# A change to a kernel

A Trainium2 kernel in raw Bass. Each change is traced through the code before it is run; then its result is given, and at the end why.

## The inputs

From the reference program:

~~~python
kernel_name = 'mk_gnn_resnorm_d1_gnn_r8_658456'
_drawn_inputs = setup_inputs
def setup_inputs(seed: int=0):
    np.random.seed(seed)
    _w = jnp.asarray
    def _rec_inputs():
        import jax
        import jax.numpy as jnp
        _gk = jax.random.key(seed)
        x = -0.0005121 + 1.001 * jax.random.normal(jax.random.fold_in(_gk, 1), (12500, 64), jnp.float32)
        src = jax.random.randint(jax.random.fold_in(_gk, 2), (400000,), 0, 12500, jnp.int32)
        dst = jnp.minimum((12500 * jax.random.uniform(jax.random.fold_in(_gk, 3), (400000,)) ** 2.0).astype(jnp.int32), 99999)
        _o = jnp.argsort(dst, stable=True)
        src = src[_o]
        dst = dst[_o]
        edge_attr_64 = -9.77346e-05 + 0.999888 * jax.random.normal(jax.random.fold_in(_gk, 12), (400000, 64), jnp.float32)
        return (x, src, dst, edge_attr_64)
    x, src, dst, edge_attr_64 = _rec_inputs()
    def _L0_gnn_setup():
        import jax, jax.numpy as jnp
        import numpy as np
        N_NODES = 6250
        N_EDGES = 100000
        NDIM_IN = 64
        EDIM = 64
        NDIM_OUT = 64
        key = jax.random.key(seed)
        ks = jax.random.split(key, 8)
        def xav(k, shape):
            fan_in, fan_out = (shape[0], shape[-1])
            std = np.sqrt(2.0) * np.sqrt(2.0 / (fan_in + fan_out))
            return jax.random.normal(k, shape, dtype=jnp.float32) * std
        return {'nfeats': jax.random.normal(ks[0], (N_NODES, NDIM_IN), dtype=jnp.float32), 'efeats': jax.random.normal(ks[1], (N_EDGES, EDIM), dtype=jnp.float32), 'W_ne': xav(ks[2], (NDIM_IN + EDIM, NDIM_OUT)), 'W_attn': xav(ks[3], (2 * NDIM_IN + EDIM, 1)), 'b_attn': jnp.zeros((1,), dtype=jnp.float32), 'W_out': xav(ks[4], (NDIM_IN + NDIM_OUT, NDIM_OUT)), 'src': jax.random.randint(ks[5], (N_EDGES,), 0, N_NODES, dtype=jnp.int64 if jax.config.jax_enable_x64 else jnp.int32), 'dst': jax.random.randint(ks[6], (N_EDGES,), 0, N_NODES, dtype=jnp.int64 if jax.config.jax_enable_x64 else jnp.int32)}
    _L0_gnn_all = _L0_gnn_setup()
    _L0_gnn_in = {k: v for k, v in _L0_gnn_all.items() if k in ('W_ne', 'W_attn', 'b_attn', 'W_out')}
    del _L0_gnn_all
    return {'x': x, 'src': src, 'dst': dst, 'edge_attr_64': edge_attr_64, 'L0_gnn_W_ne': _L0_gnn_in['W_ne'], 'L0_gnn_W_attn': _L0_gnn_in['W_attn'], 'L0_gnn_b_attn': _L0_gnn_in['b_attn'], 'L0_gnn_W_out': _L0_gnn_in['W_out']}
def setup_inputs(seed=0):
    import zlib
    import numpy as np
    out = dict(_drawn_inputs(seed))
    spreads = {}
    factors = {}
    for name, (base, spread) in spreads.items():
        noise = np.random.default_rng([zlib.crc32(name.encode()), seed]).standard_normal(out[name].shape)
        drawn = base * np.exp(spread * noise) if base else spread * noise
        out[name] = jnp.asarray(drawn.astype(out[name].dtype))
    for name, factor in factors.items():
        out[name] = (out[name] * factor).astype(out[name].dtype)
    return out
~~~

## The kernel

This version passes the check below. Parts that the changes do not touch are left out, as marked.

~~~python
from contextlib import ExitStack
import concourse.bass as bass
from concourse import mybir
F32 = mybir.dt.float32
I32 = mybir.dt.int32
U32 = mybir.dt.uint32
ALU = mybir.AluOpType
ACT = mybir.ActivationFunctionType
AX = mybir.AxisListType.X
AXY = mybir.AxisListType.XY
P = 128
J = 8
ST = P * J
RING = 10
LAG = 2
LEAD = 3
AHEAD = 3
F = 64
XW = F + 1
LEADIN = 15
EF_AT = 529
ONE_PAST = EF_AT + 8 * F
SLOT = 1056
AW = 2 * XW
SLOPE = 0.01
EPS = 1e-5
FAR = 2.0 ** 48
UNSEEN = 1e24
KEEP = 1e30
TINY = 1e-30
CB = 14
BACK = 6
WIDE = 28
def graph_attention(nc, x, src, dst, ef, w_ne, w_att, b_att, w_out, out):
    N, E = x.shape[0], src.shape[0]
    NB = -(-N // P)
    NL = N - (NB - 1) * P
    NT = -(-E // ST)
    JL = (E - (NT - 1) * ST) // P
    TURNS = (NT - 1) // RING
    PAIRS = NB // 2
    YT = YS = 7
    TC = -(-NT // P)
    EVENTS = (TURNS - YT) * RING // 2
    LAST = NB - BACK
    GROUP = RING // 2
    assert NT + 3 * EVENTS + GROUP + 1 <= J * 2 * F and 2 * RING + GROUP + 2 < WIDE
    assert TURNS * RING == NT - 1 and JL * P + (NT - 1) * ST == E and 4 < JL < J
    assert E >= ST and 4 < BACK <= 8 and 0 < LAST and TURNS > YT + 2
    assert YT * YS == PAIRS and 2 * PAIRS == NB and YS <= RING and YT < TURNS - 1
    chunks = [(b, min(CB, NB - b)) for b in range(0, NB, CB)]
    ctx = ExitStack()
    with ctx:
        def sb(name, shape, dt=F32):
            return ctx.enter_context(nc.sbuf_tensor(name, shape, dt))
        def ps(name, shape, dt=F32):
            return ctx.enter_context(nc.psum_tensor(name, shape, dt))
        def sem(name):
            return ctx.enter_context(nc.semaphore(name))
        bounds_i = nc.dram_tensor("bounds_i", (TC * P, 2), I32, kind="Internal").ap()
        bounds_f = nc.dram_tensor("bounds_f", (TC * P, 2), F32, kind="Internal").ap()
        scores = nc.dram_tensor("scores", (2, ST), F32, kind="Internal").ap()
# ... lines 63 to 79 left out
        acc = sb("acc", [P, (NB + 1) * AW])
        accv = acc[:, :].rearrange("p (b f) -> p b f", f=AW)
        node = sb("node", [P, NB + 1, 3])
        V = sb("V", [P, LEADIN + RING * SLOT + (J - 1) * XW + 2 * (EF_AT - J + 1) - SLOT])
# ... lines 84 to 91 left out
        turns = trip[:, :].rearrange("a (k w) -> a k w", w=WIDE)
        lowf = sb("lowf", [P, NT, 2])
        nidbias = sb("nidbias", [P, NT])
        half = sb("half", [P, NT, 2])
# ... lines 96 to 128 left out
        firsts = prod[0:1, 0:NT]
        ones = prod[0:1, NT:NT + EVENTS]
        reach = prod[0:1, NT + EVENTS:NT + 2 * EVENTS]
        order = prod[0:1, NT + 2 * EVENTS:NT + 3 * EVENTS + GROUP + 1]
# ... lines 133 to 140 left out
        psS = ps("psS", [P, ST])
        psT = ps("psT", [P, 2, 512])
        psG = ps("psG", [P, 512])
# ... lines 144 to 185 left out
        merged = sem("merged")
# ... lines 187 to 194 left out
        added = sem("added")
        rescaled = sem("rescaled")
# ... lines 197 to 199 left out
        table = sem("table")
        zs_ready = sem("zs_ready")
        z_turned = sem("z_turned")
        z_copied = sem("z_copied")
# ... lines 204 to 211 left out
        fin_q = sem("fin_q")
        std_ready = sem("std_ready")
        rs_ready = sem("rs_ready")
        scaled = sem("scaled")
        rows_out = [sem(f"rows_out{q}") for q in range(GROUP)]
# ... lines 217 to 223 left out
        def freed(s, k):
            return k + (1 if s == RING - 1 else 0)
        block = ctx.enter_context(nc.Block())
        def edge_rows(dram, t):
            return dram[bass.ds(t * ST, ST)] if not isinstance(t, int) else dram[t * ST:(t + 1) * ST]
        @block.sync
        def _(sp):
            full = NT - 1
            def load_src(t, s):
                sp.dma_start(srcs[:, s, :], edge_rows(src, t).rearrange("(p j) -> p j", j=J).bitcast(U32)).then_inc(idx_in[s], 16)
            def load_ef(t, s):
                sp.dma_start(Ve[:, s, :, :], (ef[bass.ds(t * ST, ST), :]).rearrange("(p j) f -> p j f", j=J)).then_inc(ef_in[s], 16)
            def load_dst(t, r):
                sp.dma_start(dbc[:, r, :], edge_rows(dst, t).rearrange("(a e) -> a e", a=1).broadcast_to((P, ST))).then_inc(d_in[r], 16)
            def store_scores(n, r):
                sp.wait_ge(u_done, n + 1)
                sp.dma_start(scores[r, :].rearrange("(p j) -> p j", j=J), u[:, r, :]).then_inc(u_out, 16)
            def spread_scores(n, r):
                sp.wait_ge(u_out, 16 * n + 16)
                sp.dma_start(ubc[:, r, :], scores[r:r + 1, :].broadcast_to((P, ST))).then_inc(u_in[r], 16)
# ... lines 244 to 265 left out
            sp.dma_start(turns[:, TURNS, 0:2], bounds_i[NT - 1:NT, :]).then_inc(trip_in, 16)
            sp.dma_start(lowf[:, :, :], bounds_f[0:NT, :].rearrange("t k -> (t k)").rearrange("(a b) -> a b", a=1).broadcast_to((P, NT * 2)).rearrange("p (t k) -> p t k", k=2)).then_inc(lowf_in, 16)
            for n in range(2):
                store_scores(n, n)
# ... lines 270 to 276 left out
            def step(k, s):
                t, n, r = RING * k + s, RING * k + (s - RING + LEAD), (s + LEAD) % 2
                store_scores(n, r)
                load_dst(n, r)
                spread_scores(n, r)
                if not isinstance(k, int) or s + AHEAD < RING:
                    ahead = (s + AHEAD) % RING
                    sp.wait_ge(h_in[ahead], 16 * J * (k + (1 if s + AHEAD >= RING else 0)))
                    load_src(t + AHEAD, ahead)
                sp.wait_ge(v_free[s], freed(s, k))
                load_ef(t, s)
            for s in range(AHEAD):
                sp.wait_ge(h_in[s], 16 * J)
                load_src(RING + s, s)
            blocks = [sp.alloc_register(f"block_sp{q}") for q in range(GROUP)]
            def finished(k):
                at = WIDE * (k - 2) + 2 * RING
                sp.load(blocks, trip[0:1, bass.ds(at, GROUP)] if not isinstance(k, int) else trip[0:1, at:at + GROUP])
            def store_rows(k, q):
                m = k - YT - 2
                at = sp.snap(blocks[q], min_val=0, max_val=NB - 3)
                sp.wait_ge(rows_out[q - 1], 16 * (m + 3) if q else 16 * (m + 2))
                sp.wait_ge(scaled, m + 2)
                sp.dma_start(out[bass.ds(at * P, P), :], ro[:, q, :]).then_inc(rows_out[q], 16)
            with sp.Fori(1, YT + 2) as k:
                for s in range(RING):
                    step(k, s)
            sp.wait_ge(table, 1)
            with sp.Fori(YT + 2, TURNS - 1) as k:
                finished(k)
                for s in range(RING):
                    step(k, s)
                    if 3 <= s < 3 + GROUP:
                        store_rows(k, s - 3)
            finished(TURNS - 1)
            for s in range(RING):
                if s == RING - AHEAD:
                    sp.wait_ge(h_in[0], 16 * J * TURNS)
                    sp.dma_start(srcs[:, 0, 0:JL], src[full * ST:E].rearrange("(p j) -> p j", j=JL).bitcast(U32)).then_inc(idx_in[0], 16)
                step(TURNS - 1, s)
                if 3 <= s < 3 + GROUP:
                    store_rows(TURNS - 1, s - 3)
            finished(TURNS)
            for s in range(RING - LEAD):
# ... lines 321 to 326 left out
                if s == 0:
                    sp.wait_ge(v_free[0], TURNS)
                    sp.dma_start(Ve[:, 0, 0:JL, :], ef[full * ST:E, :].rearrange("(p j) f -> p j f", j=JL)).then_inc(ef_in[0], 16)
            sp.wait_ge(u_done, full + 1)
            sp.dma_start(scores[full % 2, 0:JL * P].rearrange("(p j) -> p j", j=JL), u[:, full % 2, 0:JL]).then_inc(u_out, 16)
            sp.wait_ge(dnone_set, 1)
            sp.dma_start(dbc[:, full % 2, 0:JL * P], dst[full * ST:E].rearrange("(a e) -> a e", a=1).broadcast_to((P, JL * P))).then_inc(d_in[full % 2], 16)
            sp.dma_start(dbc[:, full % 2, JL * P:ST], dnone[:, :]).then_inc(d_in[full % 2], 16)
            spread_scores(full, full % 2)
            finished(TURNS + 1)
            for q in range(GROUP - 1):
                store_rows(TURNS + 1, q)
            for q in range(GROUP):
                sp.wait_ge(rows_out[q], 16 * (TURNS - YT) + (32 if q < GROUP - 1 else 16))
            sp.wait_ge(back_rows, 1)
            sp.dma_start(out[LAST * P:(NB - 1) * P, :].rearrange("(b p) f -> p b f", p=P), y0[:, LAST:NB - 1, :]).then_inc(out_done, 16)
            sp.dma_start(out[(NB - 1) * P:N, :], y0[0:NL, NB - 1, :]).then_inc(out_done, 16)
            sp.wait_ge(out_done, 32)
        @block.gpsimd
        def _(pool):
# ... lines 347 to 355 left out
            def gather(s, n):
                for j in range(n):
                    nc.gpsimd.indirect_dma_start(Vx[:, s, j, 1:XW], None, x[:, :],
                                                 bass.IndirectOffsetOnAxis(ap=srcs[:, s, j:j + 1], axis=0)).then_inc(h_in[s], 16)
            for s in range(RING):
                pool.wait_ge(idx_in[s], 16)
# ... lines 362 to 379 left out
        def _(act):
# ... lines 381 to 406 left out
            def y_pair(n):
                act.wait_ge(y_ready, n + 2)
                nc.scalar.copy(xsT[:, :], xT_y)
                nc.scalar.copy(y1[:, bass.ds(2 * n, 2), :].rearrange("p b f -> p (b f)"), y_out).then_inc(y_copied, 1)
            def x_pair(n):
                nc.scalar.copy(xs[:, :], xt[:, bass.ds(2 * n, 2), :].rearrange("p b f -> p (b f)")).then_inc(xs_ready, 1)
# ... lines 413 to 416 left out
            def weights_out(i):
                act.wait_ge(turned, g)
                nc.scalar.copy(pT[:, i, :], psT[:, i, :]).then_inc(pt[i], 1)
            def supertile(k, s, ahead):
                t = RING * k + s
                windows = act.snap(coming[s], min_val=1, max_val=NB)
                if ahead:
                    act.wait_ge(d_in[s % 2], 16 * (RING // 2 * k + s // 2) + 16)
                else:
                    act.wait_ge(d_in[s % 2], 16 * (t // 2) + 32)
                with act.Fori(0, windows) as w:
                    act.wait_ge(lowf_in, 16)
                    if ahead:
                        nc.scalar.activation(nbias[:, :], nidbias[:, bass.ds(t, 1)], ACT.Identity, bias=wshift[:, bass.ds(w, 1)]).then_inc(nbias_done, 1)
                    else:
                        here = act.snap(at_block, min_val=0, max_val=NB - 1)
                        nc.scalar.activation(nbias[:, :], nidlast[:, :], ACT.Identity, bias=wshift[:, bass.ds(here, 1)]).then_inc(nbias_done, 1)
                    act.wait_ge(nbias_done, g)
                    nc.scalar.activation(psS[:, :], dbc[:, s % 2, :], ACT.Square, bias=nbias[:, 0:1], scale=FAR).then_inc(sq_done, 1)
                    weights_out(0)
                    weights_out(1)
                    if not ahead:
                        act.wait_ge(z_turned, late)
                        nc.scalar.copy(zTs[:, :], zT_ps).then_inc(z_copied, 1)
                        for q in range(GROUP - 1):
                            act.wait_ge(rows_out[q], 16 * (TURNS - YT) + 32)
                        act.wait_ge(scaled, late_rows)
                        rows = act.snap(of_block, min_val=0, max_val=NB - 3)
                        act.dma_start(out[bass.ds(rows * P, P), :], ro[:, GROUP - 1, :]).then_inc(late_out, 16)
                        act.reg_add(late_rows, late_rows, 1)
                        act.reg_add(sent, sent, 16)
                    act.wait_ge(nn_done, g)
                    nc.scalar.activation(ebias[:, :], wnode[:, :], ACT.Identity, bias=nn[:, 0:1], scale=-1.0).then_inc(ebias_done, 1)
                    act.wait_ge(ebias_done, g)
                    nc.scalar.activation(psE[:, :], um[:, :], ACT.Exp, bias=ebias[:, 1:2], scale=SLOPE)
                    nc.scalar.activation(zb[:, :], um[:, :], ACT.Exp, bias=ebias[:, 0:1]).then_inc(e_done, 1)
                    act.wait_ge(rescaled, g)
                    nc.scalar.activation(alpha[:, :], half[:, bass.ds(t, 1), :].rearrange("p a k -> p (a k)"), ACT.Exp, scale=ebias[:, 2:3]).then_inc(alpha_done, 1)
                    if not ahead:
                        act.reg_add(of_block, at_block, -BACK)
                        act.reg_alu(of_block, of_block, 0, ALU.max)
                        act.reg_add(at_block, at_block, 1)
                        act.wait_ge(fin_q, late_var)
                        nc.scalar.activation(fs[:, GROUP - 1:GROUP], fv[:, GROUP - 1:GROUP], ACT.Sqrt, bias=epsv[:, 0:1], scale=1.0 / F).then_inc(std_ready, 1)
                        act.reg_add(late_var, late_var, 1)
                        act.reg_add(late, late, 1)
                    act.reg_add(g, g, 1)
            def counts(k):
                act.load(coming, trip[0:1, bass.ds(WIDE * k, 2 * RING)].rearrange("a (t k) -> a t k", k=2)[:, :, 1])
            act.wait_ge(trip_in, 32)
            act.wait_ge(node_set, 1)
            with act.Fori(0, YT) as k:
                counts(k)
                for s in range(RING):
# ... lines 471 to 473 left out
                    if s < YS:
                        y_pair(YS * k + s)
            def deviations(n, q, m):
                act.wait_ge(fin_q, n)
                nc.scalar.activation(fs[:, q:q + m], fv[:, q:q + m], ACT.Sqrt, bias=epsv[:, 0:1], scale=1.0 / F).then_inc(std_ready, 1)
                nc.scalar.activation(junk[:, :], epsv[:, :], ACT.Exp)
            act.wait_ge(table, 1)
            with act.Fori(YT, TURNS) as k:
                counts(k)
                for s in range(RING):
                    supertile(k, s, True)
                    if s % 2:
                        act.wait_ge(z_turned, GROUP * (k - YT) + s // 2 + 2)
                        nc.scalar.copy(zTs[:, :], zT_ps).then_inc(z_copied, 1)
                    if s == 1:
                        deviations(k - YT + 1, 0, GROUP)
            act.wait_ge(z_done, EVENTS + 1)
            act.wait_ge(y_ready, PAIRS + 2)
            nc.scalar.copy(y1[:, NB:NB + 2, :].rearrange("p b f -> p (b f)"), y_out).then_inc(y_copied, 1)
            deviations(TURNS - YT + 1, 0, GROUP)
            at_block, late, late_rows, late_var, of_block, sent = (act.alloc_register(n) for n in ("at_block", "late_act", "late_rows", "late_var", "of_block_act", "sent"))
            act.reg_mov(sent, 16)
            act.wait_ge(table, 1)
            act.load([at_block, coming[0]], ends[0:1, 0:2])
            act.load([of_block], trip[0:1, WIDE * (TURNS - 1) + 2 * RING + GROUP - 1:WIDE * (TURNS - 1) + 2 * RING + GROUP])
            act.reg_mov(late, EVENTS + 2)
            act.reg_mov(late_rows, TURNS - YT + 2)
            act.reg_mov(late_var, TURNS - YT + 2)
            act.wait_ge(rows_out[GROUP - 1], 16 * (TURNS - YT) + 16)
            supertile(TURNS, 0, False)
            weights_out(0)
            weights_out(1)
            act.wait_ge(scaled, late_rows)
            rows = act.snap(of_block, min_val=0, max_val=NB - 3)
            act.dma_start(out[bass.ds(rows * P, P), :], ro[:, GROUP - 1, :]).then_inc(late_out, 16)
            act.reg_add(sent, sent, 16)
            act.wait_ge(back_turned, 1)
            nc.scalar.copy(pT[:, 0, :], psT[:, 0, :])
            nc.scalar.copy(pT[:, 1, 0:(BACK - 4) * P], psT[:, 1, 0:(BACK - 4) * P]).then_inc(back_copied, 1)
            act.wait_ge(late_out, sent)
            act.wait_ge(back_var, 1)
            nc.scalar.activation(fs[:, :], fv[:, :], ACT.Sqrt, bias=epsv[:, 0:1], scale=1.0 / F).then_inc(back_std, 1)
        @block.vector
        def _(dve):
            steps = [0]
            def step(ins):
                steps[0] += 1
                ins.then_inc(dve_step, 1)
                dve.wait_ge(dve_step, steps[0])
# ... lines 523 to 541 left out
            def dot(b, n, w, dest):
                step(nc.vector.tensor_tensor(prod[:, 0:n * F].rearrange("p (b f) -> p b f", f=F), xt[:, b:b + n, 0:F],
                                             wa[:, w * F:(w + 1) * F].unsqueeze(1).broadcast_to((P, n, F)), ALU.mult))
                return nc.vector.tensor_reduce(dest, prod[:, 0:n * F].rearrange("p (b f) -> p b f", f=F), AX, ALU.add)
# ... lines 546 to 570 left out
            def edge_product(s):
                for k, rows in enumerate((Vx[:, s, :, 1:XW], Ve[:, s, :, :])):
                    last = nc.vector.tensor_tensor(prod[:, k * J * F:(k + 1) * J * F].rearrange("p (j f) -> p j f", f=F), rows,
                                                   wa_v[:, k:k + 1, :].broadcast_to((P, J, F)), ALU.mult)
                return last
            def edge_score(i):
                return nc.vector.tensor_reduce(u[:, i, :], prod[:, :].rearrange("p (k j f) -> p j k f", k=2, f=F), AXY, ALU.add)
# ... lines 578 to 620 left out
            coming_block = [dve.alloc_register(f"coming_block{i}") for i in range(RING)]
            coming_count = [dve.alloc_register(f"coming_count{i}") for i in range(RING)]
            dve.reg_mov(g, 1)
            for i in range(LAG + 1):
                dve.reg_mov(tile_of[i], 0)
                dve.reg_mov(block_of[i], 0)
            shares = psS[:, 0:2 * AW].rearrange("p (k w) -> p k w", k=2)
            def offsets():
                return (dve.snap(block_of[0], min_val=0, max_val=NB - 1), dve.snap(tile_of[2], min_val=0, max_val=NT - 1),
                        dve.snap(block_of[2], min_val=0, max_val=NB - 1), dve.snap(block_of[1], min_val=0, max_val=NB - 1))
            def weigh():
                dve.wait_ge(e_done, g)
                nc.vector.tensor_tensor(e1[:, :], zb[:, :], psE[:, :], ALU.max).then_inc(mx_done, 1)
            def share_out(tb):
                dve.wait_ge(turned, g)
                nc.vector.tensor_tensor(shares, psG[:, 0:AW].unsqueeze(1).broadcast_to((P, 2, AW)),
                                        half[:, bass.ds(tb, 1), :].rearrange("p a k -> p (a k)").unsqueeze(2).broadcast_to((P, 2, AW)), ALU.mult).then_inc(merged, 1)
            def merge(bb):
                dve.wait_ge(merged, g)
                nc.vector.tensor_tensor(accv[:, bass.ds(bb, 2), :], accv[:, bass.ds(bb, 2), :], shares, ALU.add).then_inc(added, 1)
            def rescale(bb):
                dve.wait_ge(added, g)
                nc.vector.tensor_tensor(accv[:, bass.ds(bb, 2), :], accv[:, bass.ds(bb, 2), :], alpha[:, :].unsqueeze(2).broadcast_to((P, 2, AW)), ALU.mult).then_inc(rescaled, 1)
            def pass_on():
                for i in range(LAG, 0, -1):
                    dve.reg_mov(tile_of[i], tile_of[i - 1])
                    dve.reg_mov(block_of[i], block_of[i - 1])
                dve.reg_add(block_of[0], block_of[0], 1)
                dve.reg_add(g, g, 1)
# ... lines 650 to 659 left out
            def prepare(f):
                b = bass.ds(f, 1)
                dve.wait_ge(z_turned, fp)
                dve.wait_ge(fin_r, fe)
                dve.wait_ge(rescaled, settled)
                nc.vector.tensor_scalar(fl[:, 0:1], accv[:, b, 0], TINY, None, ALU.max).then_inc(fin_l, 1)
                dve.wait_ge(fin_l, fp)
                nc.vector.reciprocal(fl[:, 0:1], fl[:, 0:1]).then_inc(fin_rl, 1)
                dve.wait_ge(fin_rl, fp)
                nc.vector.tensor_scalar(zs[:, :], accv[:, b, 1:1 + 2 * F].rearrange("p b f -> p (b f)"), fl[:, 0:1], None, ALU.mult).then_inc(zs_ready, 1)
                dve.reg_add(fp, fp, 1)
            def finish_block(f, q, product):
                b = bass.ds(f, 1)
                dve.wait_ge(z_done, product)
                nc.vector.tensor_tensor(zs[:, 0:F], z_out, y0[:, b, :].rearrange("p b f -> p (b f)"), ALU.add).then_inc(fin_y, 1)
                dve.wait_ge(fin_y, fe)
                nc.vector.scalar_tensor_tensor(fout[:, q, :], zs[:, 0:F], 0.0, xt[:, b, :].rearrange("p b f -> p (b f)"), ALU.max, ALU.add).then_inc(fin_r, 1)
                dve.reg_add(fe, fe, 1)
            def fold(q, n):
                squares = prod[:, 0:n * F].rearrange("p (b f) -> p b f", f=F)
                dve.wait_ge(fin_r, fe)
                nc.vector.tensor_reduce(fm[:, q:q + n], fout[:, q:q + n, :], AX, ALU.add).then_inc(fin_m, 1)
                dve.wait_ge(fin_m, ff)
                nc.vector.scalar_tensor_tensor(ro[:, q:q + n, :], fm[:, q:q + n].unsqueeze(2).broadcast_to((P, n, F)), -1.0 / F, fout[:, q:q + n, :], ALU.mult, ALU.add).then_inc(fin_c, 1)
                dve.wait_ge(fin_c, ff)
                nc.vector.tensor_tensor(squares, ro[:, q:q + n, :], ro[:, q:q + n, :], ALU.mult).then_inc(fin_s, 1)
                dve.wait_ge(fin_s, ff)
                nc.vector.tensor_reduce(fv[:, q:q + n], squares, AX, ALU.add).then_inc(fin_q, 1)
                dve.reg_add(ff, ff, 1)
            def finish_one(k, q):
                dve.wait_ge(y_ready, PAIRS + 2)
                dve.wait_ge(y_copied, PAIRS + 1)
                dve.wait_ge(z_turned, fp)
                finish_block(dve.snap(finish[q], min_val=0, max_val=NB - 3), q, fe)
            def scale(q, n):
                nc.vector.reciprocal(rs[:, q:q + n], fs[:, q:q + n]).then_inc(rs_ready, 1)
                dve.wait_ge(rs_ready, fd)
                nc.vector.tensor_tensor(ro[:, q:q + n, :], ro[:, q:q + n, :], rs[:, q:q + n].unsqueeze(2).broadcast_to((P, n, F)), ALU.mult).then_inc(scaled, 1)
                dve.reg_add(fd, fd, 1)
            def fold_group(k):
                for q in range(GROUP):
                    dve.wait_ge(rows_out[q], 16 * (k - YT + 1))
                fold(0, GROUP)
            def scale_late():
                dve.wait_ge(std_ready, late_std)
                scale(GROUP - 1, 1)
                dve.reg_add(late_std, late_std, 1)
            def tabulate():
                step(nc.vector.tensor_copy(firsts[:, 0:NT - 1].rearrange("a (k t) -> a k t", t=RING), turns[:, 0:TURNS, 0:2 * RING:2]))
                step(nc.vector.tensor_copy(firsts[:, NT - 1:NT], turns[:, TURNS, 0:1]))
                d = 1
                while d < NT:
                    step(nc.vector.tensor_tensor(firsts[:, 0:NT - d], firsts[:, 0:NT - d], firsts[:, d:NT], ALU.min))
                    d *= 2
                step(nc.vector.memset(ones[:, :], 1.0))
                step(nc.vector.memset(order[:, :], 0.0))
                step(nc.vector.tensor_scalar(reach[:, :], firsts[:, RING * YT:RING * YT + 2 * EVENTS:2], float(NB - 3), None, ALU.min))
                step(nc.vector.tensor_tensor_scan(final[:, :], ones[:, :], reach[:, :], 0.0, ALU.add, ALU.min))
                for j in range(GROUP + 2):
                    step(nc.vector.tensor_copy(turns[:, YT:TURNS, 2 * RING + j], order[:, j:j + EVENTS:GROUP]))
                step(nc.vector.tensor_copy(ends_f[:, 1:2], turns[:, TURNS, 0:1]))
                step(nc.vector.tensor_scalar(ends_f[:, 0:1], final[:, EVENTS - 3:EVENTS - 2], float(BACK - 2), ends_f[:, 1:2], ALU.add, ALU.min))
                step(nc.vector.tensor_scalar(ends_f[:, 1:2], ends_f[:, 0:1], -1.0, float(NB), ALU.mult, ALU.add))
                step(nc.vector.tensor_copy(ends[:, :], ends_f[:, :]))
                dve.sem_inc(table, 1)
            def supertile(k, s, left, y_steps=None, finishing=False):
# ... lines 726 to 731 left out
                with dve.Fori(0, coming_count[s]):
# ... lines 733 to 739 left out
                    nc.vector.tensor_tensor(picked[:, :, :], node[:, bass.ds(b, 2), :],
                                            half[:, ts, :].rearrange("p a k -> p (a k)").unsqueeze(2).broadcast_to((P, 2, 3)), ALU.mult).then_inc(wn0, 1)
                    dve.wait_ge(wn0, g)
                    nc.vector.tensor_tensor(wnode[:, :], picked[:, 0, :], picked[:, 1, :], ALU.add)
# ... lines 744 to 748 left out
                    dve.wait_ge(cmax_done, g)
                    nc.vector.scalar_tensor_tensor(bounds[:, :], slopes[:, :], cmax[:, 0:1], wnode[:, :], ALU.mult, ALU.add).then_inc(bounds_done, 1)
                    dve.wait_ge(bounds_done, g)
                    nc.vector.tensor_reduce(nn[:, :], bounds[:, :], AX, ALU.min).then_inc(nn_done, 1)
                    dve.wait_ge(nn_done, g)
                    nc.vector.scalar_tensor_tensor(node[:, bass.ds(b, 2), 2], keep[:, ts, :].rearrange("p a k -> p (a k)"), nn[:, 0:1], node[:, bass.ds(b, 2), 2],
                                                   ALU.add, ALU.min).then_inc(node_set, 1)
                    share_out(tb)
                    merge(bb)
                    rescale(bb1)
                    if left == 0 or finishing and s % 2 == 1:
                        dve.reg_mov(settled, g)
                    pass_on()
                    if left == 0:
                        finish_block(dve.snap(of_block, min_val=0, max_val=LAST - 1), GROUP - 1, product)
# ... lines 764 to 767 left out
                        dve.reg_add(at_block, at_block, 1)
                        dve.reg_add(of_block, at_block, -BACK)
                        dve.reg_alu(of_block, of_block, 0, ALU.max)
                if finishing and s == 0:
                    fold_group(k)
                if finishing and s == 3:
                    dve.wait_ge(std_ready, k - YT + 1)
                    scale(0, GROUP)
                if finishing and s % 2 == 0:
                    finish_one(k, s // 2)
                if finishing and s == 0:
                    dve.wait_ge(fin_q, k - YT + 1)
                if finishing and s % 2 == 1:
                    prepare(dve.snap(finish[s // 2 + 2], min_val=0, max_val=NB - 3))
                if left >= 2:
                    done = t + 3 if isinstance(t, int) else produced
                    dve.wait_ge(ef_in[s2], 16 * k2 + 16)
                    if not isinstance(t, int):
                        dve.reg_mov(produced, t + 3)
                    dve.wait_ge(h_in[s2], 16 * J * k2 + 16 * (J if left != 2 else JL))
                    if y_steps is not None:
                        dve.wait_ge(y_ready, y_steps + 1)
# ... lines 790 to 792 left out
                    dve.wait_ge(u_done, done)
            def counts(k, more=()):
                n = 2 * RING + len(more)
                dve.load([r for pair in zip(coming_block, coming_count) for r in pair] + list(more),
                         trip[0:1, bass.ds(WIDE * k, n)] if not isinstance(k, int) else trip[0:1, WIDE * k:WIDE * k + n])
            with dve.Fori(0, YT) as k:
                counts(k)
                for s in range(RING):
                    supertile(k, s, RING, YS * k + min(s, YS))
            tabulate()
            with dve.Fori(YT, TURNS - 1) as k:
                counts(k, finish)
                for s in range(RING):
                    supertile(k, s, RING, PAIRS + 1 if s == 0 else None, True)
            counts(TURNS - 1, finish)
            for s in range(RING):
                supertile(TURNS - 1, s, RING - s, None, True)
            dve.sem_inc(prod_done, 1)
            dve.wait_ge(y_copied, PAIRS + 2)
            fold_group(TURNS)
            dve.wait_ge(std_ready, TURNS - YT + 1)
            scale(0, GROUP - 1)
            at_block, of_block, late, late_std, product = (dve.alloc_register(n) for n in ("at_block_dve", "of_block_dve", "late_dve", "late_std", "product"))
            dve.load([coming_block[0], coming_count[0]], ends[0:1, 0:2])
            dve.sem_inc(late_out, 16)
            dve.reg_mov(late, 32)
            dve.reg_mov(late_std, TURNS - YT + 1)
            dve.reg_mov(product, EVENTS + 2)
            dve.reg_mov(at_block, coming_block[0])
            dve.reg_add(of_block, at_block, -BACK)
            dve.reg_alu(of_block, of_block, 0, ALU.max)
            supertile(TURNS, 0, 0)
            b, tb, bb, bb1 = offsets()
            weigh()
            dve.wait_ge(alpha_done, g)
            share_out(tb)
            merge(bb)
            rescale(bb1)
            pass_on()
            b, tb, bb, bb1 = offsets()
            share_out(tb)
            merge(bb)
            dve.wait_ge(added, g)
            dve.sem_inc(all_merged, 1)
            scale_late()
            rows = y0[:, LAST:NB, :]
            def wide(a):
                return a[:, :].rearrange("p (b f) -> p b f", f=F)
            def spread(a):
                return a[:, :].unsqueeze(2).broadcast_to((P, BACK, F))
# ... lines 843 to 850 left out
            step(nc.vector.tensor_tensor(wide(fy), rows, rows, ALU.mult))
            nc.vector.tensor_reduce(fv[:, :], wide(fy), AX, ALU.add).then_inc(back_var, 1)
            dve.wait_ge(back_std, 1)
            step(nc.vector.reciprocal(rs[:, :], fs[:, :]))
            nc.vector.tensor_tensor(rows, rows, spread(rs), ALU.mult).then_inc(back_rows, 1)
        @block.tensor
        def _(pe):
            pe.wait_ge(pool_step, 2)
            pe.wait_ge(w_in, 16 * 6)
            nc.tensor.transpose(psG[0:F, 0:P], wne[:, :], ident[:, :]).then_inc(wt_ready, 1)
            pe.wait_ge(wt_copied, 1)
            nc.tensor.matmul(psG[:, P:P + F], wneT[:, :], wo_z[:, :], start=True, stop=True).then_inc(wz_ready, 1)
            def y_turn():
                nc.tensor.transpose(xT_y, xs[:, :], ident[:, :])
            def y_multiply():
                return nc.tensor.matmul(y_out, xsT[:, :], wo_xx[:, :], start=True, stop=True)
            def y_pair(n):
                pe.wait_ge(xs_ready, n + 1)
                pe.wait_ge(y_copied, n + 1)
                y_turn()
                y_multiply().then_inc(y_ready, 1)
# ... lines 872 to 875 left out
            def turn(i, n):
                for j in range(4 * i, min(n, 4 * i + 4)):
                    last = nc.tensor.transpose(psT[:, i, (j - 4 * i) * P:(j - 4 * i + 1) * P],
                                               e1[:, 0:n * P].rearrange("q (p j) -> q j p", j=n)[:, j, :], ident[:, :])
                return last
            def multiply(i, s, n):
                for j in range(4 * i, min(n, 4 * i + 4)):
                    last = nc.tensor.matmul(psG[:, 0:AW], pT[:, i, (j - 4 * i) * P:(j - 4 * i + 1) * P],
                                            V[:, LEADIN + s * SLOT + XW * j:LEADIN + s * SLOT + XW * j + 2 * (EF_AT - j)].rearrange("p (k w) -> p k w", k=2)[:, :, 0:XW],
                                            start=(j == 0), stop=(j == n - 1))
                return last
            def counts(k):
                pe.load(coming, trip[0:1, bass.ds(WIDE * k, 2 * RING)].rearrange("a (t k) -> a t k", k=2)[:, :, 1])
            def window(s, n):
                pe.wait_ge(mx_done, g)
                turn(0, n)
                turn(1, n).then_inc(turned, 1)
                pe.wait_ge(merged, g)
                pe.wait_ge(pt[0], g)
                multiply(0, s, n)
                pe.wait_ge(pt[1], g)
                multiply(1, s, n)
                pe.reg_add(g, g, 1)
            def z_multiply():
                return nc.tensor.matmul(z_out, zTs[:, :], wz[:, :], start=True, stop=True)
            def z_turn():
                return nc.tensor.transpose(zT_ps, zs[:, :], ident[:, :])
            def z_step(k, q):
                pe.wait_ge(prod_done, RING * k + 2 * q + 4)
                pe.wait_ge(z_copied, GROUP * (k - YT) + q + 1)
                z_multiply().then_inc(z_done, 1)
                pe.wait_ge(zs_ready, GROUP * (k - YT) + q + 1)
                z_turn().then_inc(z_turned, 1)
            def supertile(t, s, ahead):
                with pe.Fori(0, coming[s]):
                    if not ahead:
                        pe.wait_ge(zs_ready, late)
                        z_turn().then_inc(z_turned, 1)
                        pe.reg_add(late, late, 1)
                        pe.wait_ge(z_copied, late)
                        z_multiply().then_inc(z_done, 1)
                    window(s, J if ahead else JL)
                if not isinstance(t, int):
                    pe.sem_inc(v_free[(s - 1) % RING], 1)
            pe.wait_ge(trip_in, 32)
            with pe.Fori(0, YT) as k:
                counts(k)
                for s in range(RING):
                    if s < YS:
                        pe.wait_ge(prod_done, RING * k + s + 3)
                        y_pair(YS * k + s)
                    supertile(RING * k + s, s, True)
            pe.wait_ge(y_copied, PAIRS + 1)
            pe.wait_ge(prod_done, RING * YT + 2)
            y_multiply().then_inc(y_ready, 1)
            pe.wait_ge(table, 1)
            with pe.Fori(YT, TURNS) as k:
                counts(k)
                for s in range(RING):
                    if s % 2:
                        z_step(k, s // 2)
                    supertile(RING * k + s, s, True)
            late = pe.alloc_register("late_pe")
            pe.load(coming[0:1], ends[0:1, 1:2])
            pe.reg_mov(late, EVENTS + 1)
            supertile(NT - 1, 0, False)
            nc.tensor.transpose(psT[:, 0, 0:P], ident[:, :], ident[:, :]).then_inc(turned, 1)
            pe.wait_ge(all_merged, 1)
            for j in range(BACK):
                last = nc.tensor.transpose(psT[:, j // 4, (j % 4) * P:(j % 4 + 1) * P], accv[:, LAST + j, 1:1 + 2 * F], ident[:, :])
# ... lines 946 to 950 left out
_INS = ['x', 'src', 'dst', 'edge_attr_64', 'L0_gnn_W_ne', 'L0_gnn_W_attn', 'L0_gnn_b_attn', 'L0_gnn_W_out']
_OUTS = [((12500, 64), 'float32')]
def kernel(**inputs):
# ... lines 954 to 959 left out
    for name in _INS:
        a = _np.ascontiguousarray(inputs[name])
        arrays[f"in_{name}_dram"] = a
        args.append(nc.dram_tensor(f"in_{name}_dram", a.shape, _mybir.dt.from_np(a.dtype), kind="ExternalInput").ap())
    for i, (shape, dtype) in enumerate(_OUTS):
        dt = _mybir.dt.from_np(_np.dtype(dtype))
        args.append(nc.dram_tensor(f"out_{i}_dram", shape, dt, kind="ExternalOutput").ap())
# ... lines 967 to 970 left out
~~~

## The check

Each version is built for the chip and then run in the instruction-level simulator with its race detector on. The run must end, and the outputs must be finite and agree with the reference within bounds. A version can fail by a data race, a semaphore race, a deadlock, NaN or inf, wrong values, a read of memory that it has not written, or a refusal by the build. The simulator fills memory that was never written with NaN and refuses most reads of bytes that still belong to an earlier tile. The race detector takes semaphore waits and drains, with what follows from them, as order. Queue order serves between TensorE's matmuls and transposes, except in the row-tile case below; on another engine it does not order a compute instruction's write after an earlier compute instruction's read, whatever the distance. It also counts as data races, when nothing orders them, two engines on one PSUM bank and 32-partition quadrant, reads included; two matmuls from different row tiles of one tiling mode into one bank and quadrant; and two Pool instructions in which different Q7 cores both read or both write the same 16 partitions, the cores being counted from each operand's start partition. A wait on an engine's compute instruction covers its earlier compute instructions. Most reads of SBUF or PSUM bytes last written under another tensor's name are refused, padding included.

## Change 1, to the kernel above

~~~diff
--- before.py
+++ after.py
@@ -41,12 +41,13 @@
     PAIRS = NB // 2
     YT = YS = 7
     TC = -(-NT // P)
-    EVENTS = (TURNS - YT) * RING // 2
+    EV = TURNS + (-NB // (RING // 2))
+    EVENTS = (TURNS - EV) * RING // 2
     LAST = NB - BACK
     GROUP = RING // 2
     assert NT + 3 * EVENTS + GROUP + 1 <= J * 2 * F and 2 * RING + GROUP + 2 < WIDE
     assert TURNS * RING == NT - 1 and JL * P + (NT - 1) * ST == E and 4 < JL < J
-    assert E >= ST and 4 < BACK <= 8 and 0 < LAST and TURNS > YT + 2
+    assert E >= ST and 4 < BACK <= 8 and 0 < LAST and TURNS > EV + 2 and EV > YT + 1
     assert YT * YS == PAIRS and 2 * PAIRS == NB and YS <= RING and YT < TURNS - 1
     chunks = [(b, min(CB, NB - b)) for b in range(0, NB, CB)]
     ctx = ExitStack()
@@ -293,16 +294,16 @@
                 at = WIDE * (k - 2) + 2 * RING
                 sp.load(blocks, trip[0:1, bass.ds(at, GROUP)] if not isinstance(k, int) else trip[0:1, at:at + GROUP])
             def store_rows(k, q):
-                m = k - YT - 2
+                m = k - EV - 2
                 at = sp.snap(blocks[q], min_val=0, max_val=NB - 3)
                 sp.wait_ge(rows_out[q - 1], 16 * (m + 3) if q else 16 * (m + 2))
                 sp.wait_ge(scaled, m + 2)
                 sp.dma_start(out[bass.ds(at * P, P), :], ro[:, q, :]).then_inc(rows_out[q], 16)
-            with sp.Fori(1, YT + 2) as k:
+            with sp.Fori(1, EV + 2) as k:
                 for s in range(RING):
                     step(k, s)
             sp.wait_ge(table, 1)
-            with sp.Fori(YT + 2, TURNS - 1) as k:
+            with sp.Fori(EV + 2, TURNS - 1) as k:
                 finished(k)
                 for s in range(RING):
                     step(k, s)
@@ -337,7 +338,7 @@
             for q in range(GROUP - 1):
                 store_rows(TURNS + 1, q)
             for q in range(GROUP):
-                sp.wait_ge(rows_out[q], 16 * (TURNS - YT) + (32 if q < GROUP - 1 else 16))
+                sp.wait_ge(rows_out[q], 16 * (TURNS - EV) + (32 if q < GROUP - 1 else 16))
             sp.wait_ge(back_rows, 1)
             sp.dma_start(out[LAST * P:(NB - 1) * P, :].rearrange("(b p) f -> p b f", p=P), y0[:, LAST:NB - 1, :]).then_inc(out_done, 16)
             sp.dma_start(out[(NB - 1) * P:N, :], y0[0:NL, NB - 1, :]).then_inc(out_done, 16)
@@ -439,7 +440,7 @@
                         act.wait_ge(z_turned, late)
                         nc.scalar.copy(zTs[:, :], zT_ps).then_inc(z_copied, 1)
                         for q in range(GROUP - 1):
-                            act.wait_ge(rows_out[q], 16 * (TURNS - YT) + 32)
+                            act.wait_ge(rows_out[q], 16 * (TURNS - EV) + 32)
                         act.wait_ge(scaled, late_rows)
                         rows = act.snap(of_block, min_val=0, max_val=NB - 3)
                         act.dma_start(out[bass.ds(rows * P, P), :], ro[:, GROUP - 1, :]).then_inc(late_out, 16)
@@ -477,29 +478,32 @@
                 act.wait_ge(fin_q, n)
                 nc.scalar.activation(fs[:, q:q + m], fv[:, q:q + m], ACT.Sqrt, bias=epsv[:, 0:1], scale=1.0 / F).then_inc(std_ready, 1)
                 nc.scalar.activation(junk[:, :], epsv[:, :], ACT.Exp)
-            act.wait_ge(table, 1)
-            with act.Fori(YT, TURNS) as k:
+            with act.Fori(YT, EV) as k:
+                counts(k)
+                for s in range(RING):
+                    supertile(k, s, True)
+            with act.Fori(EV, TURNS) as k:
                 counts(k)
                 for s in range(RING):
                     supertile(k, s, True)
                     if s % 2:
-                        act.wait_ge(z_turned, GROUP * (k - YT) + s // 2 + 2)
+                        act.wait_ge(z_turned, GROUP * (k - EV) + s // 2 + 2)
                         nc.scalar.copy(zTs[:, :], zT_ps).then_inc(z_copied, 1)
                     if s == 1:
-                        deviations(k - YT + 1, 0, GROUP)
+                        deviations(k - EV + 1, 0, GROUP)
             act.wait_ge(z_done, EVENTS + 1)
             act.wait_ge(y_ready, PAIRS + 2)
             nc.scalar.copy(y1[:, NB:NB + 2, :].rearrange("p b f -> p (b f)"), y_out).then_inc(y_copied, 1)
-            deviations(TURNS - YT + 1, 0, GROUP)
+            deviations(TURNS - EV + 1, 0, GROUP)
             at_block, late, late_rows, late_var, of_block, sent = (act.alloc_register(n) for n in ("at_block", "late_act", "late_rows", "late_var", "of_block_act", "sent"))
             act.reg_mov(sent, 16)
             act.wait_ge(table, 1)
             act.load([at_block, coming[0]], ends[0:1, 0:2])
             act.load([of_block], trip[0:1, WIDE * (TURNS - 1) + 2 * RING + GROUP - 1:WIDE * (TURNS - 1) + 2 * RING + GROUP])
             act.reg_mov(late, EVENTS + 2)
-            act.reg_mov(late_rows, TURNS - YT + 2)
-            act.reg_mov(late_var, TURNS - YT + 2)
-            act.wait_ge(rows_out[GROUP - 1], 16 * (TURNS - YT) + 16)
+            act.reg_mov(late_rows, TURNS - EV + 2)
+            act.reg_mov(late_var, TURNS - EV + 2)
+            act.wait_ge(rows_out[GROUP - 1], 16 * (TURNS - EV) + 16)
             supertile(TURNS, 0, False)
             weights_out(0)
             weights_out(1)
@@ -624,22 +628,23 @@
             for i in range(LAG + 1):
                 dve.reg_mov(tile_of[i], 0)
                 dve.reg_mov(block_of[i], 0)
-            shares = psS[:, 0:2 * AW].rearrange("p (k w) -> p k w", k=2)
             def offsets():
                 return (dve.snap(block_of[0], min_val=0, max_val=NB - 1), dve.snap(tile_of[2], min_val=0, max_val=NT - 1),
                         dve.snap(block_of[2], min_val=0, max_val=NB - 1), dve.snap(block_of[1], min_val=0, max_val=NB - 1))
             def weigh():
                 dve.wait_ge(e_done, g)
                 nc.vector.tensor_tensor(e1[:, :], zb[:, :], psE[:, :], ALU.max).then_inc(mx_done, 1)
-            def share_out(tb):
+            def merge(tb, bb, k):
+                b = bass.ds(bb + k, 1)
+                return nc.vector.scalar_tensor_tensor(accv[:, b, :].rearrange("p b f -> p (b f)"), psG[:, 0:AW], half[:, bass.ds(tb, 1), k],
+                                                      accv[:, b, :].rearrange("p b f -> p (b f)"), ALU.mult, ALU.add)
+            def merge_both(tb, bb):
                 dve.wait_ge(turned, g)
-                nc.vector.tensor_tensor(shares, psG[:, 0:AW].unsqueeze(1).broadcast_to((P, 2, AW)),
-                                        half[:, bass.ds(tb, 1), :].rearrange("p a k -> p (a k)").unsqueeze(2).broadcast_to((P, 2, AW)), ALU.mult).then_inc(merged, 1)
-            def merge(bb):
-                dve.wait_ge(merged, g)
-                nc.vector.tensor_tensor(accv[:, bass.ds(bb, 2), :], accv[:, bass.ds(bb, 2), :], shares, ALU.add).then_inc(added, 1)
+                merge(tb, bb, 0).then_inc(added, 1)
+                merge(tb, bb, 1).then_inc(merged, 1)
             def rescale(bb):
                 dve.wait_ge(added, g)
+                dve.wait_ge(merged, g)
                 nc.vector.tensor_tensor(accv[:, bass.ds(bb, 2), :], accv[:, bass.ds(bb, 2), :], alpha[:, :].unsqueeze(2).broadcast_to((P, 2, AW)), ALU.mult).then_inc(rescaled, 1)
             def pass_on():
                 for i in range(LAG, 0, -1):
@@ -698,7 +703,7 @@
                 dve.reg_add(fd, fd, 1)
             def fold_group(k):
                 for q in range(GROUP):
-                    dve.wait_ge(rows_out[q], 16 * (k - YT + 1))
+                    dve.wait_ge(rows_out[q], 16 * (k - EV + 1))
                 fold(0, GROUP)
             def scale_late():
                 dve.wait_ge(std_ready, late_std)
@@ -713,10 +718,10 @@
                     d *= 2
                 step(nc.vector.memset(ones[:, :], 1.0))
                 step(nc.vector.memset(order[:, :], 0.0))
-                step(nc.vector.tensor_scalar(reach[:, :], firsts[:, RING * YT:RING * YT + 2 * EVENTS:2], float(NB - 3), None, ALU.min))
+                step(nc.vector.tensor_scalar(reach[:, :], firsts[:, RING * EV:RING * EV + 2 * EVENTS:2], float(NB - 3), None, ALU.min))
                 step(nc.vector.tensor_tensor_scan(final[:, :], ones[:, :], reach[:, :], 0.0, ALU.add, ALU.min))
                 for j in range(GROUP + 2):
-                    step(nc.vector.tensor_copy(turns[:, YT:TURNS, 2 * RING + j], order[:, j:j + EVENTS:GROUP]))
+                    step(nc.vector.tensor_copy(turns[:, EV:TURNS, 2 * RING + j], order[:, j:j + EVENTS:GROUP]))
                 step(nc.vector.tensor_copy(ends_f[:, 1:2], turns[:, TURNS, 0:1]))
                 step(nc.vector.tensor_scalar(ends_f[:, 0:1], final[:, EVENTS - 3:EVENTS - 2], float(BACK - 2), ends_f[:, 1:2], ALU.add, ALU.min))
                 step(nc.vector.tensor_scalar(ends_f[:, 1:2], ends_f[:, 0:1], -1.0, float(NB), ALU.mult, ALU.add))
@@ -753,8 +758,7 @@
                     dve.wait_ge(nn_done, g)
                     nc.vector.scalar_tensor_tensor(node[:, bass.ds(b, 2), 2], keep[:, ts, :].rearrange("p a k -> p (a k)"), nn[:, 0:1], node[:, bass.ds(b, 2), 2],
                                                    ALU.add, ALU.min).then_inc(node_set, 1)
-                    share_out(tb)
-                    merge(bb)
+                    merge_both(tb, bb)
                     rescale(bb1)
                     if left == 0 or finishing and s % 2 == 1:
                         dve.reg_mov(settled, g)
@@ -771,12 +775,12 @@
                 if finishing and s == 0:
                     fold_group(k)
                 if finishing and s == 3:
-                    dve.wait_ge(std_ready, k - YT + 1)
+                    dve.wait_ge(std_ready, k - EV + 1)
                     scale(0, GROUP)
                 if finishing and s % 2 == 0:
                     finish_one(k, s // 2)
                 if finishing and s == 0:
-                    dve.wait_ge(fin_q, k - YT + 1)
+                    dve.wait_ge(fin_q, k - EV + 1)
                 if finishing and s % 2 == 1:
                     prepare(dve.snap(finish[s // 2 + 2], min_val=0, max_val=NB - 3))
                 if left >= 2:
@@ -799,24 +803,28 @@
                 counts(k)
                 for s in range(RING):
                     supertile(k, s, RING, YS * k + min(s, YS))
+            with dve.Fori(YT, EV) as k:
+                counts(k)
+                for s in range(RING):
+                    supertile(k, s, RING, PAIRS + 1 if s == 0 else None)
             tabulate()
-            with dve.Fori(YT, TURNS - 1) as k:
+            with dve.Fori(EV, TURNS - 1) as k:
                 counts(k, finish)
                 for s in range(RING):
-                    supertile(k, s, RING, PAIRS + 1 if s == 0 else None, True)
+                    supertile(k, s, RING, None, True)
             counts(TURNS - 1, finish)
             for s in range(RING):
                 supertile(TURNS - 1, s, RING - s, None, True)
             dve.sem_inc(prod_done, 1)
             dve.wait_ge(y_copied, PAIRS + 2)
             fold_group(TURNS)
-            dve.wait_ge(std_ready, TURNS - YT + 1)
+            dve.wait_ge(std_ready, TURNS - EV + 1)
             scale(0, GROUP - 1)
             at_block, of_block, late, late_std, product = (dve.alloc_register(n) for n in ("at_block_dve", "of_block_dve", "late_dve", "late_std", "product"))
             dve.load([coming_block[0], coming_count[0]], ends[0:1, 0:2])
             dve.sem_inc(late_out, 16)
             dve.reg_mov(late, 32)
-            dve.reg_mov(late_std, TURNS - YT + 1)
+            dve.reg_mov(late_std, TURNS - EV + 1)
             dve.reg_mov(product, EVENTS + 2)
             dve.reg_mov(at_block, coming_block[0])
             dve.reg_add(of_block, at_block, -BACK)
@@ -825,14 +833,14 @@
             b, tb, bb, bb1 = offsets()
             weigh()
             dve.wait_ge(alpha_done, g)
-            share_out(tb)
-            merge(bb)
+            merge_both(tb, bb)
             rescale(bb1)
+            dve.wait_ge(rescaled, g)
             pass_on()
             b, tb, bb, bb1 = offsets()
-            share_out(tb)
-            merge(bb)
+            merge_both(tb, bb)
             dve.wait_ge(added, g)
+            dve.wait_ge(merged, g)
             dve.sem_inc(all_merged, 1)
             scale_late()
             rows = y0[:, LAST:NB, :]
@@ -902,9 +910,9 @@
                 return nc.tensor.transpose(zT_ps, zs[:, :], ident[:, :])
             def z_step(k, q):
                 pe.wait_ge(prod_done, RING * k + 2 * q + 4)
-                pe.wait_ge(z_copied, GROUP * (k - YT) + q + 1)
+                pe.wait_ge(z_copied, GROUP * (k - EV) + q + 1)
                 z_multiply().then_inc(z_done, 1)
-                pe.wait_ge(zs_ready, GROUP * (k - YT) + q + 1)
+                pe.wait_ge(zs_ready, GROUP * (k - EV) + q + 1)
                 z_turn().then_inc(z_turned, 1)
             def supertile(t, s, ahead):
                 with pe.Fori(0, coming[s]):
@@ -928,14 +936,18 @@
             pe.wait_ge(y_copied, PAIRS + 1)
             pe.wait_ge(prod_done, RING * YT + 2)
             y_multiply().then_inc(y_ready, 1)
-            pe.wait_ge(table, 1)
-            with pe.Fori(YT, TURNS) as k:
+            with pe.Fori(YT, EV) as k:
+                counts(k)
+                for s in range(RING):
+                    supertile(RING * k + s, s, True)
+            with pe.Fori(EV, TURNS) as k:
                 counts(k)
                 for s in range(RING):
                     if s % 2:
                         z_step(k, s // 2)
                     supertile(RING * k + s, s, True)
             late = pe.alloc_register("late_pe")
+            pe.wait_ge(table, 1)
             pe.load(coming[0:1], ends[0:1, 1:2])
             pe.reg_mov(late, EVENTS + 1)
             supertile(NT - 1, 0, False)
~~~

### Trace

1. The hunks, in order:
   - Constants: `EV` added, `EVENTS` derived from it, asserts changed.
   - SP: `m` in `store_rows`, the loop bounds and the closing `rows_out` counts move from YT to EV.
   - ACT: the late `rows_out` count moves to EV. The loop from YT is split into YT..EV (plain) and EV..TURNS (z copies, `deviations`). One wait on `table` goes; late registers are rebased.
   - DVE: `shares` in psS, `share_out` and the old `merge` go. `merge_both` uses two `scalar_tensor_tensor` from psG into `accv`; `added` goes to the first, `merged` to the second. `rescale` waits both.
   - DVE: `fold_group`, `tabulate` and the `std_ready`/`fin_q` counts are rebased; a plain loop YT..EV precedes `tabulate`; the tail gains waits on `rescaled` and `merged`.
   - PE: `z_step` is rebased, its loop is split, and the `table` wait moves to before the `ends` load.

2. Numbers: N=12500 gives NB=98, NL=84. NT=391, JL=5, TURNS=39, PAIRS=49. `-NB // 5` is (-98)//5 = -20, so EV=19 and EVENTS=20*10/2=100 (160 before). Asserts: 391+300+6=697 <= 1024; 39 > 21; 19 > 8. All hold.

3. Do the tabulate slices fit? `firsts[190:390:2]` has 100 elements, as `reach` has. `turns[:, 19:39, 20+j]` has 20, and `order[j:j+100:5]` has 20 for j=0..6. `final[97:98]` lies inside 100. Shapes agree.

4. Are 100 events enough to finish all blocks? The scan is final[i]=min(final[i-1]+1, reach[i]) from 0, so it never skips a block. dst is about 12500u² sorted, so tile t starts near block 97.66*(t*1024/400000)². Tile 190 gives about 23, so the early chain is i+1. Near i=60 (tile 310) reach is about 61 and takes over. At i=93 (tile 376) it is about 90, at i=94 about 91, at i=97 (tile 384) about 94. The step cap i+1 is 94 and 98 there, so the tail is set by reach, as with 160 events ending at the same tile 388.

5. The late end: `ends` holds min(94+4, first block of tile 390, about 97) = 97, with 98-97=1 trip. `of_block`=97-6=91, which is at most LAST-1=91. Blocks 92 to 97 go through the back path. These tail values are those of the old table, so the late pairing is kept. `final`'s definition and the late `prepare` are left out.

6. Is a block finished too soon? With `final` placed after the 3 leading zeros of `order` (its line is left out), final[i] is prepared at event i+1, tile 190+2i+3. The chain leaves f only once reach says tiles from 190+2i+2 on start at f+1 or later, so f's windows are merged by then, and `prepare` waits `rescaled` for `settled`. A premature row is rewritten later, with `rows_out` ordering the stores.

7. SP trips. `Fori(1, 21)`, then `wait_ge(table, 1)`, then 21..37. At k=21, `finished` reads row 19, the first row tabulated, and m=0 asks `rows_out[4]` for 32 and the others for 48, as m=0 did at k=9. At the end m=40-21=18. `fold_group(19)` asks for 16, as k=7 did. The shift is uniform; the initial increments are in left-out lines.

8. z counts. PE at k=19 asks `z_copied` >= q+1 and `zs_ready` >= q+1; ACT asks `z_turned` >= s//2+2. Those were the values at k=7. The last turn has 5*19+4+1=100=EVENTS, so `z_done` reaches the awaited EVENTS+1 given the same seed increment. Nothing waits for z in turns 7..18. `prod_done` stays absolute in k, and DVE still produces in those turns.

9. `y_multiply` remains after turn 6 on PE with `prod_done` >= 72. DVE's matching wait moved into the YT..EV loop: `PAIRS + 1 if s == 0`, that is `y_ready` >= 51, met at k=7. `finish_one` still waits `y_ready` and `y_copied`. No cycle.

10. Does dropping ACT's and PE's `table` wait let them read an unwritten table? In 19..38 both read only columns 0..19 of row k, loaded under `trip_in`; `tabulate` writes columns 20..26. The bytes are disjoint. PE's `ends` load follows its moved wait, and ACT's loads of `ends` and column 24 follow the wait kept there. DVE reads its own table after `step` waits.

11. Is the new merge legal? One PSUM tensor input (psG) and one SBUF input (`accv`): the Trainium skill's PSUM page allows at most one PSUM tensor input for a VectorE instruction. The scalar `half[:, bass.ds(tb, 1), k]` is [P,1] fp32. `bb+1` is at most 98 and `accv` has 99 blocks. The product and sum are the old arithmetic.

12. Does the merge read `accv` before the previous rescale has landed? The skill's VectorE page says the drain does not make a same-engine read after write safe, so a wait is needed. The old `merge` had the `merged` wait on its own `share_out`, which covered the earlier rescale; that wait is gone. In the loop, however, `dve.wait_ge(nn_done, g)` stands just before: nn of window g was issued on DVE after rescale g-1, and a wait on an engine's compute instruction covers its earlier compute instructions. The loop is ordered.

13. The tail has no nn. With G windows, tail one has g=G+1. It waits `alpha_done` >= G+1; ACT's last increment follows its own `wait_ge(rescaled, g)` with g=G. This takes one seed increment, which the lag also needs: DVE at g uses alpha of window g-1. Tail two has the added `dve.wait_ge(rescaled, g)`. Both are ordered.

14. The two merges write different blocks and read psG. `rescale(bb1)` can overlap both and waits `added` and `merged`, each incremented once per window. `all_merged` follows both waits. Does PE overwrite psG early? `pe.wait_ge(merged, g)` precedes `multiply`, and `merged` is on the second merge, covering the first read too.

15. Does removing the psS write free a wait someone relied on? Shares had no reader but DVE. ACT's next Square into psS follows `rescaled` >= g, which follows DVE's psS reads before nn. `merged` and `added` still reach the same totals, so PE and `rescale` see the same counts.

16. `prepare` reads `accv[f]` at the end of an odd supertile; the next writes to `accv` come after that window's `nn_done` wait, which covers the read. `tabulate`'s use of `prod` at turn 19 comes after the score reduction whose `u_done` is waited.

17. Weighing: the riskiest new access is `merge` reading and writing `accv` without the old `merged` wait. It is closed by `dve.wait_ge(nn_done, g)` in the loop and by `alpha_done` and the added `rescaled` wait in the tail. What remains open is only in left-out lines (seed increments, a possible YT there). Forecast: the version passes.

Verdict before the run: it passes the check (chance of passing: 83 in 100).

### Result

The version passed the check. It also gave the right result on a Trainium2 chip.

## Why change 1 passed

A near version failed with a data race:

~~~text
RaceCondition: Single-core race (core 0)
READ(acc) without proper synchronization with prior op WRITE(acc) which is DVE instruction #6209, but this READ is only synchronized with DVE instructions through #6208.
Prior Instruction I-8759 : DVE TensorTensor out=[dt.float32@acc_set:R[DVE_tmp_8764][[12870, 128], [1, 260]]] in=[dt.float32@acc_set:R[DVE_tmp_8764][[12870, 128], [1, 260]], dt.float32@alpha_set:[[2, 128], [1, 2], [0, 130]]] op=AluOpType.mult  update:S[rescaled]++1
[cut]
~~~

From that version to this one:

~~~diff
--- before.py
+++ after.py
@@ -836,4 +836,5 @@
             merge_both(tb, bb)
             rescale(bb1)
+            dve.wait_ge(rescaled, g)
             pass_on()
             b, tb, bb, bb1 = offsets()
~~~

The easiest place to break was the order between `rescale` and the next merge. The removed `share_out` and `merge` pair had `dve.wait_ge(merged, g)` between them. That wait on a later DVE instruction also covered the earlier `rescale`, before `accv` was read. In `merge_both` the first instruction reads `accv` after waiting only on `turned`.

Inside the loop, `dve.wait_ge(nn_done, g)` precedes `merge_both`. The reduction that raises `nn_done` is a DVE instruction issued after the previous window's `rescale`, so the wait covers it. The first tail merge follows `dve.wait_ge(alpha_done, g)`, which ACT raises after its own wait on `rescaled`. The second tail merge has no such step, and the added `dve.wait_ge(rescaled, g)` supplies the order.

The near version lacks just that line. Its message names a DVE multiply of `acc` by `alpha` that updates `rescaled`, and a READ(acc) synchronized only through #6208 while the write is #6209. The reader is not named in the part shown, but it is the second tail merge: the only differing line stands in front of it, and after `pass_on` its `bb` is the `bb1` that the tail `rescale` has just written.

The rule is on the VectorE skill page: the drain does not make a same-engine read after write safe. The race detector enforces it.

The trace in hindsight. The forecast was right. Steps 12 and 13 decided it: they asked whether a merge reads `accv` before the previous `rescale` has landed, and closed the loop by `nn_done` and the tail by `alpha_done` and the added `rescaled` wait. The near version's message confirms the last of these.

Step 7 has one false number: at k=40 `store_rows` has m=40-21=19, not 18. Its conclusion, a uniform shift, does not rest on that number. The other recounted values hold: NT=391, TURNS=39, EV=19, EVENTS=100, 697 of 1024.

Step 13 inferred one seed increment on `alpha_done`, and steps 7 and 8 assumed seed increments for `rows_out` and `z_done`; those lines are left out. Step 6 inferred where `final` lies in `order`. The pass settles the doubts about the seed increments for the simulator, and the right result was also obtained on a chip.

To carry over. When a fused VectorE instruction replaces a pair with a semaphore wait between them, check at every call site, the unrolled tail included, which remaining wait covers the previous VectorE write of the accumulator it reads.
